# A change to a kernel

A Trainium2 kernel in raw Bass. Each change is traced through the code before it is run; then its result is given, and at the end why.

## The inputs

The reference program's inputs, by name, type and shape:

~~~text
x: float32 [1, 128, 256]
ctx_768: float32 [1, 12544, 192]
L0_xattn_Wq: float32 [256, 256]
L0_xattn_bq: float32 [256]
L0_xattn_Wk: float32 [192, 256]
L0_xattn_bk: float32 [256]
L0_xattn_Wv: float32 [192, 256]
L0_xattn_bv: float32 [256]
L0_xattn_W1: float32 [256, 512]
L0_xattn_b1: float32 [512]
L0_xattn_W2: float32 [512, 256]
L0_xattn_b2: float32 [256]
L0_attn_c_attn_w: float32 [256, 768]
L0_attn_c_attn_b: float32 [768]
L0_attn_c_proj_w: float32 [256, 256]
L0_attn_c_proj_b: float32 [256]
L0_ffn_Wg: float32 [256, 8]
L0_ffn_bg: float32 [8]
L0_ffn_W1: float32 [8, 256, 1024]
L0_ffn_b1: float32 [8, 1024]
L0_ffn_W2: float32 [8, 1024, 256]
L0_ffn_b2: float32 [8, 256]
L1_xattn_Wq: float32 [256, 1024]
L1_xattn_Wk: float32 [192, 1024]
L1_xattn_Wv: float32 [192, 1024]
L1_xattn_Wo: float32 [1024, 256]
L1_xattn_bo: float32 [256]
L1_attn_W: float32 [256, 256]
L1_ffn_router_kernel_DE: float32 [256, 8]
L1_ffn_kernel_gating_EDF: float32 [8, 256, 512]
L1_ffn_kernel_up_EDF: float32 [8, 256, 512]
L1_ffn_kernel_down_EFD: float32 [8, 512, 256]
~~~

## The kernel

This version passes the check below. Parts that the changes do not touch are left out, as marked.

~~~python
from contextlib import ExitStack
import numpy as np
import concourse.bass as bass
from concourse import mybir
F32 = mybir.dt.float32
F16 = mybir.dt.float16
ALU = mybir.AluOpType
ACT = mybir.ActivationFunctionType
AX = mybir.AxisListType
P = 128
EPS = 1e-5
H = 16
VS = 32.0
EXP_SHIFT = 8 * 0.6931471805599453
VS16 = float(np.array([VS, VS], np.float16).view(np.float32)[0])
class Settle:
    def __init__(self, engine, sem):
        self.engine, self.sem, self.n = engine, sem, 0
    def __call__(self, ins):
        self.n += 1
        ins.then_inc(self.sem, 1)
        self.engine.wait_ge(self.sem, self.n)
def bc(ap, axis, shape):
    return ap.unsqueeze(axis).to_broadcast(shape)
def by_rows(region, a, n):
    return region[:, 0:a * n].rearrange("p (a n) -> p a n", a=a)
def perceiver_kernel(nc, d, out):
    _, N_TOK, D = d["x"].shape
    _, M, C = d["ctx_768"].shape
    NE = d["L0_ffn_Wg"].shape[1]
# ... lines 31 to 33 left out
    NT = M // P
    CH = 7
    NCH = NT // CH
    assert NT % CH == 0
    CW = CH * C
    MAXC = 448
    MAXB = 2
    CLEN = CH * P
    assert CLEN == MAXB * MAXC
    CB = C - P
    NF, NF1 = F0 // P, F1 // P
    with ExitStack() as ctx:
        def sb(name, shape, dt):
            return ctx.enter_context(nc.sbuf_tensor(name, shape, dt))
        def sem(name):
            return ctx.enter_context(nc.semaphore(name))
# ... lines 50 to 68 left out
        W = sb("W", [P, 15680], F32)
# ... lines 70 to 83 left out
        ps = ctx.enter_context(nc.psum_tensor("ps", [P, 8, 512], F32))
        col_in = att[:, 0:P]
        bk_scaled = small[:, 234:236]
        def dram(name, shape, dt=F16):
            return nc.dram_tensor(name, shape, dt, kind="Internal").ap()
# ... lines 89 to 96 left out
        POOL_SPLITS = 4
        COLS_IN, TAIL_IN, GATE_IN = 6 * 16, 14 * 16, 16 * 16
        PROJ_IN = (3 * 16, 6 * 16)
        WV_IN = (2 * 16, 4 * 16)
        REST_IN = (3 * 16, 4 * 16)
        def exp0_in(e):
            return 32 * (e // 3 + 1)
        dve_own, pool_own = sem("dve_own"), sem("pool_own")
        constants, rows_blank, keys_const = sem("constants"), sem("rows_blank"), sem("keys_const")
        col_blank, ident16_made, cols_turned, cols_made = (
            sem(n) for n in ("col_blank", "ident16_made", "cols_turned", "cols_made"))
        ctx_hi_cast, ctx_split = sem("ctx_hi_cast"), sem("ctx_split")
        ab_turned, lo_turned = sem("ab_turned"), sem("lo_turned")
        hi_out, b_out, lo_out = (sem(n) for n in ("hi_out", "b_out", "lo_out"))
        ln_var, ln_rstd, ln_xn, ln_turned, ln_made = (
            sem(n) for n in ("ln_var", "ln_rstd", "ln_xn", "ln_turned", "ln_made"))
        q_projected, q_hi, q_low, q_placed = (sem(n) for n in ("q_projected", "q_hi", "q_low", "q_placed"))
        wk_scaled, wk_made, wv_made = sem("wk_scaled"), sem("wk_made"), sem("wv_made")
        max_scored, max_reduced, max_copied, max_merged, maxima_made, shift_made, shift_turned, rows_made = (
            sem(n) for n in ("max_scored", "max_reduced", "max_copied", "max_merged", "maxima_made", "shift_made",
                             "shift_turned", "rows_made"))
        keys_summed, keys_hi, keys_low = (sem(n) for n in ("keys_summed", "keys_hi", "keys_low"))
        values_summed, values_hi, values_made = (sem(n) for n in ("values_summed", "values_hi", "values_made"))
        values0_summed, values0_out = sem("values0_summed"), sem("values0_out")
        scored, exped, low_made, weighed, att_made = (
            sem(n) for n in ("scored", "exped", "low_made", "weighed", "att_made"))
        outT_made, outT_turned = sem("outT_made"), sem("outT_turned")
        tail_blank = sem("tail_blank")
        step_pe, step_act, step_dve = sem("step_pe"), sem("step_act"), sem("step_dve")
        gate_in, gate_exped, gate_made, gate_pr = (sem(n) for n in ("gate_in", "gate_exped", "gate_made", "gate_pr"))
        x_made = sem("x_made")
        hid_summed, hid_made, hid_act, exp_summed, exp_added = (
            sem(n) for n in ("hid_summed", "hid_made", "hid_act", "exp_summed", "exp_added"))
        CL, row = {}, 0
        for name, n in (("L0_xattn_bq", 2), ("L0_xattn_bk", 2), ("L0_xattn_bv", 2), ("L0_xattn_b1", 4),
                        ("L0_attn_c_attn_b", 4), ("L0_ffn_b1", NE * F0 // P)):
            CL[name] = row
            row += n
        BR = {name: n for n, name in enumerate(("L0_xattn_b2", "L0_attn_c_attn_b", "L0_attn_c_proj_b",
                                                "L1_xattn_bo", "L0_ffn_bg"))}
        def col(name, i):
            return cols[:, CL[name] + i:CL[name] + i + 1]
        def row_select(name):
            return ident[0:8, BR[name]:BR[name] + 1].to_broadcast([8, P])
        class XA:
            pass
        L0, L1 = XA(), XA()
        L0.n, L0.dh, L0.hp, L0.inner = 0, 16, 8, 256
        L0.wq, L0.wk, L0.wv = W[:, 0:512], W[:, 512:1024], W[:, 1024:1536]
        L0.wk16 = wv16[:, :, 256:512]
# ... lines 147 to 149 left out
        L0.dram = dram("keys0_hi", (256, M)), dram("keys0_low", (256, M))
        L0.every, L0.shift_rows = 8, slice(96, 128)
        L1.n, L1.dh, L1.hp, L1.inner = 1, 64, 2, 1024
        L1.wq, L1.wk = W[:, 0:2048], W[:, 2048:4096]
        L1.wv, L1.wo = stage[:, 0:2048], stage[:, 2048:4096]
        L1.wk16 = spare.rearrange("p (a n) -> p a n", a=4)
        L1.running = W[:, 7168:14336].bitcast(F16).rearrange("p (h k) -> p h k", h=H)
        L1.k_parts = ([p16_flat[:, n * CLEN:(n + 1) * CLEN] for n in range(4)]
                      + [W[:, 14784 + 448 * n:14784 + 448 * (n + 1)].bitcast(F16) for n in range(2)])
        L1.copied = [r.bitcast(F16) for r in (att[:, 0:448], att[:, 448:896], W[:, 14336:14784])]
        L1.dram = dram("keys1_hi", (1024, M)), dram("keys1_low", (1024, M))
        L1.every, L1.shift_rows = 4, slice(64, 96)
        for L in (L0, L1):
            L.nI = L.inner // P
            L.nB = NCH * L.nI
        L0.k0, L1.k0 = 0, L0.nB
        L0.gw, L1.gw = 256, 512
        L1.vw, L1.per_bank = 2 * L1.dh + 2, 3
        QUERIES = (1, 2)
        W1_OFF, W2_OFF, CA_OFF = 7616, 8640, 9664
        def wview(off, a, b):
            return W[:, off:off + a * b].rearrange("p (a b) -> p a b", a=a)
        def v_tile(n):
            w = 8 * L1.vw
            return v16[:, n % 2 * w:(n % 2 + 1) * w].rearrange("p (h c) -> p h c", h=8)
# ... lines 175 to 180 left out
        def turns_of(L):
            turns = [("ab", 0, 0), ("lo", 0, 0)] if L is L0 else []
            turns.append(("keys", 0, 0))
            for b in range(L.nB):
# ... lines 185 to 195 left out
        TURNS = (turns_of(L0), turns_of(L1))
        def is_direct(L, c, h):
            return (h + c) % L.every == 1
        N_RED, N_COP, N_MRG, PREV = {}, {}, {}, {}
        for L in (L0, L1):
            for c in range(NCH):
                for h in range(H):
                    begun = any((L.n, k, h) in N_COP for k in range(c))
                    if is_direct(L, c, h):
                        N_RED[L.n, c, h] = len(N_RED) + 1
                    else:
                        N_COP[L.n, c, h] = len(N_COP) + 1
                        if begun:
                            N_MRG[L.n, c, h] = len(N_MRG) + 1
                            PREV[L.n, c, h] = max(k for k in range(c) if (L.n, k, h) in N_COP)
        def n_max(L, c, h):
            return (L.n * NCH + c) * H + h + 1
        def k_part(L, b, part):
            return L.k_parts[2 * ((L.k0 + b) % 3) + part]
        def part_stores(L, c):
            last = L.k0 + (c + 1) * L.nI - 1
            return [16 * ((last - n) // 3 + 1) for n in range(3)]
# ... lines 218 to 222 left out
                return [(hi_out, n + 1), (b_out, n + 1)]
            if kind == "lo":
                return [(lo_out, n + 1)]
            if kind == "keys":
                return [(keys_low, L.k0 + n + 1)]
            if kind == "values":
                return [(values0_out, 2 * n + h + 1)]
            if is_direct(L, n, h):
                return [(max_reduced, N_RED[L.n, n, h])]
            return [(max_copied, N_COP[L.n, n, h])]
        KW0 = [r.bitcast(F16).rearrange("p (s k) -> p s k", s=8) for r in (stage[:, 0:3584], W[:, 1536:5120])]
        p_whole = [p16_flat.bitcast(F32), W[:, 5568:7616]]
        VW0 = L0.dh + 1
        VT0, VROW = H * VW0, CH * H * VW0 + 16
        VPARTS = ((0, 4), (4, CH))
        v_out = spare.bitcast(F32)
        v_in = [W[:, 11200 + n * VROW:11200 + (n + 1) * VROW] for n in range(2)]
        values_dram = dram("values0", (NCH, P, VROW), F32)
        O0_BANK, T0_BANK = 6, 7
        KW1 = [[W[:, o:o + 3584].bitcast(F16).rearrange("p (h k) -> p h k", h=8) for o in (7168 * n, 7168 * n + 3584)]
               for n in range(2)]
        V1_BANK, O1_BANK = 4, 5
        def n_scored1(g, t, j):
            return 2 * NT + (g * NT + t) * 2 + j + 1
        def out_cols(h):
            o = (h % L1.per_bank) * L1.vw
            return ps[:, O1_BANK + h // L1.per_bank, o:o + L1.vw]
        def p_split(part, b, j):
            o = (2 * part + b) * 1024 + j * 512
            return p16_flat[:, o:o + 512]
        EXPERT0 = (stage[:, 0:4096], W[:, 11200:15296], W[:, 0:4096])
        halves = [t[:, n * (M // 2):(n + 1) * (M // 2)].bitcast(F32) for n in range(2) for t in (ctxT_a_hi, ctxT_a_lo, ctxT_b)]
        EXPERT1 = [r[:, 0:3072] for r in halves] + [W[:, 0:3072], W[:, 3072:6144]]
        wa, wr = by_rows(W[:, 14336:14848], 2, D), by_rows(W[:, 14848:14864], 2, NE)
        sa_attT = scratch[:, 0:2 * P].rearrange("p (a q) -> p a q", a=2)
        ff_hT = scratch[:, 256:256 + 4 * P].rearrange("p (a q) -> p a q", a=4)
        qkT = scratch[:, 0:512].rearrange("p (a q) -> p a q", a=4)
        v_tok = scratch[:, 512:768]
        sa_spread = scratch[:, 768:768 + 2048].rearrange("p (h q) -> p h q", h=H)
        sa_probT = scratch[:, 768:768 + 2048].rearrange("p (h q) -> p h q", h=H)
        sa_prob = scratch[:, 2816:2816 + 2048].rearrange("p (h q) -> p h q", h=H)
        wT = scratch[0:8, 4480:4480 + P]
        hT2 = [scratch[:, 1024 * n:1024 * (n + 1)].rearrange("p (f q) -> p f q", f=NF) for n in range(2)]
# ... lines 266 to 274 left out
        D_AT, D_HID, D_SPREAD, D_CENTRED, D_PT, D_ATT, D_VCEN, D_VROWS = range(1, 9)
        def sync(sp):
            def load_blocks(s, region, src):
                a, n = src.shape[0] // P, src.shape[1]
                sp.dma_start(by_rows(region, a, n), src.rearrange("(a p) n -> p a n", p=P)).then_inc(s, 16)
            def load_split(s, region, src):
                n = src.shape[1]
                sp.dma_start(region[:, 0:n], src[0:P, :]).then_inc(s, 16)
                sp.dma_start(region[0:CB, n:2 * n], src[P:C, :]).then_inc(s, 16)
            ctx_dram = d["ctx_768"][0].rearrange("(p t) c -> p (t c)", p=P)
            def load_chunk(c):
                if c >= 3:
                    sp.wait_ge(ctx_hi_cast, c - 2)
                    sp.wait_ge(ctx_split, c - 2)
                sp.dma_start(ctx32[c % 3], ctx_dram[:, c * CW:(c + 1) * CW]).then_inc(ld_ctx[c % 3], 16)
            def store_keys(L, b):
                c, i = b // L.nI, b % L.nI
                n = L.k0 + b
                rows, ks = slice(i * P, (i + 1) * P), slice(c * CLEN, (c + 1) * CLEN)
                sp.wait_ge(keys_hi, n + 1)
                sp.dma_start(L.dram[0][rows, ks], k_part(L, b, 0)).then_inc(st_hi[n % 3], 16)
                sp.wait_ge(keys_low, n + 1)
                sp.dma_start(L.dram[1][rows, ks], k_part(L, b, 1)).then_inc(st_low[n % 3], 16)
            def wait_stores(L, c):
                for n, value in enumerate(part_stores(L, c)):
                    sp.wait_ge(st_hi[n], value)
                    sp.wait_ge(st_low[n], value)
            def load_keys0(c):
                wait_stores(L0, c)
                if c >= 2:
                    sp.wait_ge(scored, 2 * (c - 1) * CH)
                for r, part in enumerate((0, 1, 0)):
                    src = L0.dram[part][:, c * CLEN:(c + 1) * CLEN].rearrange("(s p) k -> p s k", p=32)
                    sp.dma_start(KW0[c % 2][32 * r:32 * (r + 1), :, :], src).then_inc(ld_keys[c % 2], 16)
            def store_values(c):
                for u, (a, b) in enumerate(VPARTS):
                    own = slice(a * VT0, b * VT0 if u == 0 else VROW)
                    sp.wait_ge(values0_out, 2 * c + u + 1)
                    sp.dma_start(values_dram[c, :, own], v_out[:, own]).then_inc(st_val[u], 16)
            def load_values0(c):
                for u in range(2):
                    sp.wait_ge(st_val[u], 16 * (c + 1))
                if c >= 2:
                    sp.wait_ge(weighed, (c - 1) * CH)
                sp.dma_start(v_in[c % 2], values_dram[c]).then_inc(ld_val[c % 2], 16)
            def load_keys1(n):
                g, c = n // NCH, n % NCH
                wait_stores(L1, c)
                if n >= 2:
                    sp.wait_ge(scored, n_scored1((n - 2) // NCH, ((n - 2) % NCH + 1) * CH - 1, 1))
                both, hi = KW1[n % 2]
                ks, rows = slice(c * CLEN, (c + 1) * CLEN), slice(g * 512, (g + 1) * 512)
                for dst, part in ((both[0:64, :, :], 0), (both[64:P, :, :], 1), (hi[0:64, :, :], 0)):
                    src = L1.dram[part][rows, ks].rearrange("(h p) k -> p h k", p=64)
                    sp.dma_start(dst, src).then_inc(ld_keys[n % 2], 16)
# ... lines 330 to 371 left out
            def load_expert0(e):
                region = EXPERT0[e % 3]
                load_blocks(ld_exp[e % 3], region[:, 0:2048], d["L0_ffn_W1"][e])
                load_blocks(ld_exp[e % 3], region[:, 2048:4096], d["L0_ffn_W2"][e])
            for c in range(2, NCH):
                load_keys0(c)
                load_values0(c)
            sp.wait_ge(scored, 2 * NT)
            load_expert0(0)
            load_expert0(2)
            sp.wait_ge(weighed, NT)
            load_expert0(1)
            for e in range(1, NE + 1):
# ... lines 385 to 395 left out
            def load_expert1(e):
                region = EXPERT1[e]
                load_blocks(ld_exp1[e], region[:, 0:1024], d["L1_ffn_kernel_gating_EDF"][e])
                load_blocks(ld_exp1[e], region[:, 1024:2048], d["L1_ffn_kernel_up_EDF"][e])
                load_blocks(ld_exp1[e], region[:, 2048:3072], d["L1_ffn_kernel_down_EFD"][e])
# ... lines 401 to 413 left out
            for n in range(2, 2 * NCH):
                load_keys1(n)
                if n == NCH + NCH // 2 + 2:
                    sp.wait_ge(values_summed, NT + NT // 2)
                    for e in range(3):
                        load_expert1(e)
            sp.wait_ge(scored, n_scored1(1, (NCH - 1) * CH - 1, 1))
            for e in (6, 7):
                load_expert1(e)
            sp.wait_ge(values_summed, 2 * NT)
            for e in (3, 4, 5):
                load_expert1(e)
# ... lines 426 to 430 left out
            def rsqrt_var(k):
                rstd = small[:, 8:9]
                pool.wait_ge(ln_var, k + 1)
                pool.tensor_tensor(rstd, rstd, minus_half[:, :], ALU.pow).then_inc(ln_rstd, 1)
            def split_weights16(w, dst, n):
                top, rest = w[:, 0:n], w[0:CB, n:2 * n]
                settle(pool.tensor_scalar(top, top, VS, None, ALU.mult))
                settle(pool.tensor_copy(dst[:, 0, :], top))
                settle(pool.tensor_tensor(dst[:, 1, :], top, dst[:, 0, :], ALU.subtract))
                settle(pool.tensor_scalar(rest, rest, VS, None, ALU.mult))
                settle(pool.tensor_copy(dst[0:CB, 2, :], rest))
                settle(pool.tensor_tensor(dst[0:CB, 3, :], rest, dst[0:CB, 2, :], ALU.subtract))
                return pool.tensor_copy(dst[CB:P, 2, :], rest)
# ... lines 444 to 537 left out
        def tensor(pe):
            def mm(out_, lhsT, rhs, start, stop, **kw):
                return pe.matmul(out_, lhsT, rhs, start=start, stop=stop, **kw)
            def turn_xn(k, bank):
                pe.wait_ge(ln_xn, k + 1)
                pe.transpose(ps[:, bank, 0:P], xn[:, 0:P], ident[:, :])
                pe.transpose(ps[:, bank, P:2 * P], xn[:, P:2 * P], ident[:, :]).then_inc(ln_turned, 1)
            def project_q(L):
                wq = by_rows(L.wq, 2, L.inner)
                pe.wait_ge(ld_w, PROJ_IN[L.n])
                pe.wait_ge(ln_made, 1 if L is L0 else 4)
                for i in range(L.nI):
                    o = ps[:, 7, i * P:(i + 1) * P] if L is L0 else ps[:, 6 + i // 4, i % 4 * P:(i % 4 + 1) * P]
                    for a in range(2):
                        ins = mm(o, wq[:, a, i * P:(i + 1) * P], xnT[:, a, :], a == 0, a == 1)
                    if L is L0 or i == L.nI - 1:
                        ins.then_inc(q_projected, 1)
            def turn_ab(c, slot):
                c16 = ctx16[c % 4]
                hi, b = (ps[:, 2 * slot + n, :].bitcast(F16) for n in range(2))
                pe.wait_ge(ctx_split, c + 1)
                for t in range(CH):
                    pe.transpose(hi[:, t * P:(t + 1) * P], c16[:, t, 0:P], ident16[:, :])
                for t in range(CH):
                    s = slice(t * P, (t + 1) * P)
                    pe.transpose(b[0:CB, s], c16[:, t, P:C], ident16[:, :])
                    ins = pe.transpose(b[CB:P, s], c16[:, t, C + P:2 * C], ident16[:, :])
                ins.then_inc(ab_turned, 1)
            def turn_lo(c, slot):
                lo = ps[:, 2 * slot, :].bitcast(F16)
                for t in range(CH):
                    ins = pe.transpose(lo[:, t * P:(t + 1) * P], ctx16[c % 4][:, t, C:C + P], ident16[:, :])
                ins.then_inc(lo_turned, 1)
# ... lines 571 to 587 left out
            def score_maxima(L, c, h, slot):
                b = c * L.nI + h // L.hp
                pe.wait_ge(keys_hi, L.k0 + b + 1)
                hs = slice(h * P, (h + 1) * P)
                for n in range(MAXB):
                    ins = mm(ps[:, 2 * slot + n, 0:MAXC], q_max[:, hs],
                             k_part(L, b, 0)[:, n * MAXC:(n + 1) * MAXC], True, True)
                ins.then_inc(max_scored, 1)
            def value_products(o, ks, vs):
                mm(o, ctxT_a_hi[:, ks], wv16[:, 0, vs], True, False)
                mm(o, ctxT_a_hi[:, ks], wv16[:, 1, vs], False, False)
                mm(o, ctxT_a_lo[:, ks], wv16[:, 0, vs], False, False)
                mm(o, ctxT_b[:, ks], wv16[:, 2, vs], False, False)
                return mm(o, ctxT_b[:, ks], wv16[:, 3, vs], False, True)
            def values0(c, u, slot):
                pe.wait_ge(wv_made, 1)
                a, b = VPARTS[u]
                for t in range(a, b):
                    k = c * CH + t
                    ins = value_products(ps[:, 2 * slot + (t - a) // 2, (t - a) % 2 * L0.gw:((t - a) % 2 + 1) * L0.gw],
                                         slice(k * P, (k + 1) * P), slice(0, L0.gw))
                ins.then_inc(values0_summed, 1)
            def first_pass(L):
                for i, (kind, n, h) in enumerate(TURNS[L.n]):
                    for left in turn_left(L, i - 4):
                        pe.wait_ge(*left)
                    if i == 3:
                        pe.wait_ge(q_low, 4) if L is L1 else pe.wait_ge(q_hi, 2)
                    if kind == "ab":
                        turn_ab(n, i % 4)
# ... lines 618 to 624 left out
                    elif kind == "values":
                        values0(n, h, i % 4)
                    else:
                        if n == 0:
                            pe.wait_ge(q_hi, h // L.hp + 1 if L is L0 else 4)
                        score_maxima(L, n, h, i % 4)
                pe.wait_ge(shift_made, L.n + 1)
                bank = O0_BANK if L is L0 else O1_BANK
                mm(ps[L.shift_rows, bank, 0:P], shift_pair, ident[:, :], True, True).then_inc(shift_turned, 1)
            def score0(t, j):
                n, c = 2 * t + j, t // CH
                bank = n % 3 * 2
                if n >= 3:
                    pe.wait_ge(exped, n - 2)
                if t % CH == 0 and j == 0:
                    pe.wait_ge(ld_keys[c % 2], 48 * (c // 2 + 1))
                own = slice(t % CH * P, (t % CH + 1) * P)
                for i in range(4):
                    s = 4 * j + i
                    ins = mm(ps[:, bank + i // 2, i % 2 * 256:(i % 2 + 1) * 256], KW0[c % 2][:, s, own],
                             q_one[:, s * 256:(s + 1) * 256], True, True)
                ins.then_inc(scored, 1)
            def weigh0(t):
                c = t // CH
                pe.wait_ge(exped, 2 * t + 2)
                if t % CH == 0:
                    pe.wait_ge(ld_val[c % 2], 16 * (c // 2 + 1))
                for k in range(4):
                    for i in range(4):
                        h = 4 * k + i
                        v0 = t % CH * VT0 + h * VW0
                        ins = mm(ps[32 * i:32 * (i + 1), O0_BANK, k * P:(k + 1) * P], v_in[c % 2][:, v0:v0 + 32],
                                 p_whole[t % 2][:, h * P:(h + 1) * P], t == 0 and k == 0, t == NT - 1,
                                 skip_group_check=True)
                ins.then_inc(weighed, 1)
            def attend0():
                first_pass(L0)
                pe.wait_ge(keys_const, 1)
                pe.wait_ge(q_placed, 1)
                pe.wait_ge(rows_made, 1)
                for t in range(NT + 1):
                    if t < NT:
                        for j in range(2):
                            score0(t, j)
                    if t:
                        weigh0(t - 1)
                pe.wait_ge(outT_made, 1)
                for k in range(4):
                    ins = pe.transpose(ps[:, T0_BANK, k * P:(k + 1) * P], att[:, 512 + k * P:512 + (k + 1) * P],
                                       ident[:, :])
                ins.then_inc(outT_turned, 1)
            def score1(g, t, j):
                i, n = (g * NT + t) * 2 + j, g * NCH + t // CH
                bank = i % 4
                if i >= 4:
                    pe.wait_ge(low_made, i - 3)
                if t % CH == 0 and j == 0:
                    pe.wait_ge(ld_keys[n % 2], 48 * (NCH // 2) + 48 * (n // 2 + 1))
                own = slice(t % CH * P, (t % CH + 1) * P)
                both, hi = KW1[n % 2]
                for k in range(4):
                    hh = 4 * j + k
                    qs = slice((8 * g + hh) * P, (8 * g + hh + 1) * P)
                    o = ps[:, bank, k * P:(k + 1) * P]
                    mm(o, both[:, hh, own], q_one[:, qs], True, False)
                    ins = mm(o, hi[:, hh, own], q_two[:, qs], False, True)
                ins.then_inc(scored, 1)
            def weigh1(g, t):
                i, b = g * NT + t, t % 2
                pe.wait_ge(exped, n_scored1(g, t, 1))
                pe.wait_ge(values_made, i + 1)
                pe.wait_ge(low_made, 2 * i + 2)
                if t == 0 and g:
                    pe.wait_ge(att_made, 2)
                v4 = v_tile(i)
                kw = dict(skip_group_check=True)
                for h in range(8):
                    o = out_cols(h)
                    hh = slice(h % 4 * P, (h % 4 + 1) * P)
                    mm(o, p_split(0, b, h // 4)[:, hh], v4[:, h, :], t == 0 and h % L1.per_bank == 0, False, **kw)
                    ins = mm(o[:, 0:L1.dh + 2], p_split(1, b, h // 4)[:, hh], v4[:, h, 0:L1.dh + 2], False,
                             t == NT - 1, **kw)
                ins.then_inc(weighed, 1)
            def attend1():
                first_pass(L1)
                pe.wait_ge(wv_made, 2)
                pe.wait_ge(keys_const, 3)
                for g in range(2):
                    for t in range(NT + 1):
                        if t < NT:
                            if g or t:
                                pe.wait_ge(values_made, g * NT + t)
                            value_products(ps[:, V1_BANK, 0:L1.gw], slice(t * P, (t + 1) * P),
                                           slice(g * L1.gw, (g + 1) * L1.gw)).then_inc(values_summed, 1)
                            if g == 0 and t == 0:
                                pe.wait_ge(q_placed, 2)
                                pe.wait_ge(rows_made, 2)
                            for j in range(2):
                                score1(g, t, j)
                        if t:
                            weigh1(g, t - 1)
            pe.wait_ge(constants, 1)
            pe.wait_ge(ld_bias, COLS_IN)
            pe.transpose(ps[:, 7, 0:P], col_in, ident[:, :]).then_inc(cols_turned, 1)
            pe.wait_ge(cols_made, 1)
            pe.wait_ge(ident16_made, 1)
            attend0()
            pe.wait_ge(att_made, 1)
            pe.wait_ge(ld_bias, TAIL_IN)
            pe.wait_ge(ld_w2, REST_IN[0])
            for i in range(2):
                ins = pe.transpose(ps[:, 0, i * P:(i + 1) * P], att[:, i * P:(i + 1) * P], ident[:, :])
            ins.then_inc(step_pe, 1)
            pe.wait_ge(step_dve, D_AT)
# ... lines 739 to 804 left out
            def down0(e):
                b = e % 2
                w2 = by_rows(EXPERT0[e % 3][:, 2048:4096], NF, D)
                pe.wait_ge(hid_made, 2 * (e + 1))
                if e >= 2:
                    pe.wait_ge(exp_added, e - 1)
                for f in range(NF):
                    ins = mm(ps[:, 6 + b, 0:D], hT2[b][:, f, :], w2[:, f, :], f == 0, f == NF - 1)
                ins.then_inc(exp_summed, 1)
# ... lines 814 to 851 left out
            def hidden1(e):
                b = e % 2
                region = EXPERT1[e]
                pe.wait_ge(ld_exp1[e], 48)
                if e >= 2:
                    pe.wait_ge(hid_made, 2 * NE + e - 1)
                for o, w in ((ps[:, 2 + 2 * b, :], by_rows(region[:, 0:1024], 2, F1)),
                             (ps[:, 3 + 2 * b, :], by_rows(region[:, 1024:2048], 2, F1))):
                    for f in range(NF1):
                        for a in range(2):
                            ins = mm(o[:, f * P:(f + 1) * P], w[:, a, f * P:(f + 1) * P], xnT[:, a, :], a == 0, a == 1)
                    ins.then_inc(hid_summed, 1)
            def down1(e):
                b = e % 2
                wdn = by_rows(EXPERT1[e][:, 2048:3072], NF1, D)
                pe.wait_ge(hid_made, 2 * NE + e + 1)
                if e >= 2:
                    pe.wait_ge(exp_added, NE + e - 1)
                for f in range(NF1):
                    ins = mm(ps[:, 6 + b, 0:D], fuse[b][:, f, :], wdn[:, f, :], f == 0, f == NF1 - 1)
                ins.then_inc(exp_summed, 1)
# ... lines 873 to 877 left out
        def scalar(act):
            def exp(out_, in_, scale=1.0):
                return act.activation(out_, in_, ACT.Exp, scale=scale)
            def copy_xnT(k, bank):
                act.wait_ge(ln_turned, k + 1)
                act.copy(xnT[:, :, :], ps[:, bank, 0:2 * P].rearrange("p (a b) -> p a b", a=2)).then_inc(ln_made, 1)
            def cast_chunk(c):
                act.wait_ge(ld_ctx[c % 3], 16 * (c // 3 + 1))
                if c >= 4:
                    act.wait_ge(lo_turned, c - 3)
                act.copy(ctx16[c % 4][:, :, 0:C],
                         ctx32[c % 3].rearrange("p (t c) -> p t c", t=CH)).then_inc(ctx_hi_cast, 1)
            def keys_out(L, b, slot):
# ... lines 891 to 897 left out
                if L is L0:
                    i = b % L.nI
                    ins = act.activation(dst, src, ACT.Identity, bias=bk_scaled[:, i:i + 1])
                else:
                    ins = act.copy(dst, src)
                ins.then_inc(keys_hi, 1)
            def copy_maxima(L, c, h, slot):
                src = ps[:, 2 * slot:2 * slot + 2, 0:MAXC]
                act.wait_ge(max_scored, n_max(L, c, h))
                if m := N_MRG.get((L.n, c, h)):
                    if m > 3:
                        act.wait_ge(max_merged, m - 3)
                    dst = L.copied[m % 3]
                else:
                    dst = L.running[:, h, :]
                act.copy(dst.rearrange("p (n k) -> p n k", n=MAXB), src).then_inc(max_copied, 1)
            def first_pass(L):
                for i, (kind, n, h) in enumerate(TURNS[L.n]):
                    if kind == "ab":
                        if n + 2 < NCH:
                            cast_chunk(n + 2)
                        act.wait_ge(ab_turned, n + 1)
                        act.copy(ctxT_a_hi[:, n * CLEN:(n + 1) * CLEN],
                                 ps[:, i % 4 * 2, :].bitcast(F16)[:, 0:CLEN]).then_inc(hi_out, 1)
                    elif kind == "keys":
                        keys_out(L, n, i % 4)
                    elif kind == "max" and not is_direct(L, n, h):
                        copy_maxima(L, n, h, i % 4)
            def attend0():
                first_pass(L0)
                for t in range(NT):
                    for j in range(2):
                        n = 2 * t + j
                        act.wait_ge(scored, n + 1)
                        if t >= 2:
                            act.wait_ge(weighed, t - 1)
                        exp(p_whole[t % 2][:, j * 1024:(j + 1) * 1024].rearrange("p (b k) -> p b k", b=2),
                            ps[:, n % 3 * 2:n % 3 * 2 + 2, :], 1.0 / VS).then_inc(exped, 1)
            def attend1():
                first_pass(L1)
                for n, value in enumerate(part_stores(L1, NCH - 1)):
                    act.wait_ge(st_hi[n], value)
                    act.wait_ge(st_low[n], value)
                for g in range(2):
                    for t in range(NT):
                        i = g * NT + t
                        for j in range(2):
                            bank = (2 * i + j) % 4
                            act.wait_ge(scored, n_scored1(g, t, j))
                            if i >= 2:
                                act.wait_ge(weighed, NT + i - 1)
                            exp(p_split(0, t % 2, j), ps[:, bank, :], 1.0 / VS)
                            exp(ps[:, bank, :], ps[:, bank, :], 1.0 / VS).then_inc(exped, 1)
            def copy_attT(n, dst, bank, value):
                nb = -(-n // 4)
                w = min(n, 4) * P
                act.wait_ge(step_pe, value)
                return act.copy(dst.rearrange("p (b i) q -> p b (i q)", b=nb), ps[:, bank:bank + nb, 0:w])
            def gate(k, second):
                act.wait_ge(gate_pr, 1 if k == 0 else 2)
                exp(g_pr, g_pr).then_inc(gate_exped, 1)
                if second:
                    act.wait_ge(gate_pr, 3)
                    exp(g_pr, g_pr).then_inc(gate_exped, 1)
            act.wait_ge(cols_turned, 1)
            act.copy(cols[:, :], ps[:, 7, 0:P]).then_inc(cols_made, 1)
            cast_chunk(0)
            cast_chunk(1)
            copy_xnT(0, 6)
            attend0()
            copy_xnT(1, 0)
            act.wait_ge(step_pe, PE_V)
            act.copy(v_tok, ps[:, 2, 0:D]).then_inc(step_act, 1)
            act.wait_ge(step_dve, D_CENTRED)
            exp(sa_prob, sa_prob).then_inc(step_act, 1)
            act.wait_ge(step_pe, PE_PT)
            act.copy(sa_probT[:, 0:8, :].rearrange("p (b j) q -> p b (j q)", b=2), ps[:, 0:2, :]).then_inc(step_act, 1)
            copy_attT(2, sa_attT, 5, PE_AT2).then_inc(step_act, 1)
            copy_xnT(2, 0)
            gate(0, False)
            act.wait_ge(step_pe, PE_WT)
            act.copy(wT, ps[0:8, 2, 0:P]).then_inc(step_act, 1)
            def gelu0(e):
                b = e % 2
                for k in range(NF // 4):
                    act.wait_ge(hid_summed, 2 * e + k + 1)
                    if e >= 2:
                        act.wait_ge(exp_summed, e - 1)
                    for j in range(4):
                        f = 4 * k + j
                        ins = act.activation(hT2[b][:, f, :], ps[:, 2 + 2 * b + k, j * P:(j + 1) * P],
                                             ACT.Gelu_apprx_tanh, bias=col("L0_ffn_b1", e * NF + f))
                    ins.then_inc(hid_made, 1)
# ... lines 991 to 994 left out
            wk_b = L1.wk[0:CB, 1024:2048]
            act.activation(L1.wk16[:, 0, :], L1.wk[:, 0:1024], ACT.Copy, scale=VS)
            act.activation(L1.wk16[0:CB, 2, :], wk_b, ACT.Copy, scale=VS)
            act.activation(L1.wk16[CB:P, 2, :], wk_b, ACT.Copy, scale=VS).then_inc(wk_scaled, 1)
            copy_xnT(3, 6)
            act.wait_ge(q_projected, 3)
# ... lines 1001 to 1003 left out
            for j in range(2):
                rows = slice(64 * j, 64 * (j + 1))
                act.activation(by_head[rows, :, :, j, :], q4[rows], ACT.Copy, scale=0.125).then_inc(q_hi, 1)
            attend1()
            copy_attT(8, attT1, 1, PE_AT3).then_inc(step_act, 1)
            copy_xnT(4, 0)
            act.wait_ge(step_dve, D_VCEN)
            exp(prob, prob).then_inc(step_act, 1)
            act.wait_ge(step_pe, PE_VT)
            act.copy(probT, ps[:, 2, 0:P])
            act.copy(va_rows, ps[0:1, 2, P:4 * P]).then_inc(step_act, 1)
            copy_xnT(5, 0)
            gate(1, True)
# ... lines 1017 to 1022 left out
        def vector(dve):
            settle = Settle(dve, dve_own)
            def ts(out_, a, s1, s2, op0, op1=None):
                if op1 is None:
                    return dve.tensor_scalar(out_, a, s1, None, op0)
                return dve.tensor_scalar(out_, a, s1, s2, op0, op1)
            def tt(out_, a, b, op):
                return dve.tensor_tensor(out_, a, b, op)
            def layernorm(k):
                stats, mv, rstd = small[:, 0:6], small[:, 6:8], small[:, 8:9]
                settle(dve.bn_stats(stats, x[:, :]))
                settle(dve.bn_aggr(mv, stats))
                ts(rstd, mv[:, 1:2], EPS, None, ALU.add).then_inc(ln_var, 1)
                dve.wait_ge(ln_rstd, k + 1)
                ts(xn[:, :], x[:, :], mv[:, 0:1], rstd, ALU.subtract, ALU.mult).then_inc(ln_xn, 1)
            def residual(bank, value, n):
                dve.wait_ge(step_pe, value)
                tt(x[:, :], ps[:, bank, 0:D], x[:, :], ALU.add).then_inc(x_made, 1)
                dve.wait_ge(x_made, n)
            def split_chunk(c):
                whole = ctx32[c % 3].rearrange("p (t c) -> p t c", t=CH)
                dve.wait_ge(ld_ctx[c % 3], 16 * (c // 3 + 1))
                dve.wait_ge(ctx_hi_cast, c + 1)
                tt(ctx16[c % 4][:, :, C:2 * C], whole, ctx16[c % 4][:, :, 0:C], ALU.subtract).then_inc(ctx_split, 1)
            def keys_low_out(L, b, slot):
                n = L.k0 + b
# ... lines 1049 to 1053 left out
                if L is L0:
                    i = b % L.nI
                    ins = dve.scalar_tensor_tensor(out=low, in0=src, scalar=bk_scaled[:, i:i + 1], in1=hi,
                                                   op0=ALU.add, op1=ALU.subtract)
                else:
                    ins = tt(low, src, hi, ALU.subtract)
                ins.then_inc(keys_low, 1)
            def merge(L, c, h):
                m = N_MRG[L.n, c, h]
                dve.wait_ge(max_copied, N_COP[L.n, c, h])
                if before := N_MRG.get((L.n, PREV[L.n, c, h], h)):
                    dve.wait_ge(max_merged, before)
                tt(L.running[:, h, :], L.running[:, h, :], L.copied[m % 3], ALU.max).then_inc(max_merged, 1)
            def first_pass(L):
                turns = TURNS[L.n]
                settle(dve.memset(mpart, -3e38))
                for i in range(len(turns) + 2):
                    kind, n, h = turns[i] if i < len(turns) else ("end", 0, 0)
                    if kind == "ab":
                        if n + 2 < POOL_SPLITS:
# ... lines 1074 to 1097 left out
                for _ in range(4):
                    w //= 2
                    settle(tt(L.running[:, :, 0:w], L.running[:, :, 0:w], L.running[:, :, w:2 * w], ALU.max))
                dve.tensor_reduce(mpart[:, :, 4], L.running[:, :, 0:w], AX.X, ALU.max).then_inc(maxima_made, 1)
                dve.wait_ge(maxima_made, L.n + 1)
                settle(dve.tensor_reduce(mx_all, mpart, AX.X, ALU.max))
                settle(ts(mx_all, mx_all, -1.0 / VS, EXP_SHIFT, ALU.mult, ALU.add))
                settle(dve.tensor_copy(shift_hi, mx_all))
                dve.tensor_copy(shift_pair[:, 0:H], shift_hi)
                tt(shift_pair[:, H:2 * H], mx_all, shift_hi, ALU.subtract).then_inc(shift_made, 1)
                rows, bank = L.shift_rows, O0_BANK if L is L0 else O1_BANK
                dve.wait_ge(shift_turned, L.n + 1)
                dve.wait_ge(rows_blank, 2 * L.n + 1)
                tt((q_one if L is L0 else q_two)[rows, :].rearrange("p (h q) -> p h q", h=H),
                   bc(ps[rows, bank, 0:P], 1, [32, H, P]), bc(by16[rows, :], 2, [32, H, P]), ALU.mult).then_inc(rows_made, 1)
            def place_q0():
                dve.wait_ge(q_projected, 2)
                for g in range(2):
                    settle(ts(qT[:, g, :], ps[:, 7, g * P:(g + 1) * P], col("L0_xattn_bq", g), 0.25, ALU.add, ALU.mult))
                    settle(dve.tensor_copy(q_part[:, g, :], qT[:, g, :]))
                    tt(q_rest[:, g, :], qT[:, g, :], q_part[:, g, :], ALU.subtract)
                    tt(q_max[:, g * 1024:(g + 1) * 1024].rearrange("p (h q) -> p h q", h=8),
                       bc(q_part[:, g, :], 1, [P, 8, P]), bc(head16[:, :], 2, [P, 8, P]), ALU.mult).then_inc(q_hi, 1)
            def values0_copy(c, u, slot):
                a, b = VPARTS[u]
                src = ps[:, 2 * slot:2 * slot + 2, :].rearrange("p b (h c) -> p (b h) c", c=L0.dh)
                dst = v_out[:, a * VT0:b * VT0].rearrange("p (h c) -> p h c", c=VW0)
                dve.wait_ge(values0_summed, 2 * c + u + 1)
                if c:
                    dve.wait_ge(st_val[u], 16 * c)
                dve.tensor_copy(dst[:, :, 0:L0.dh], src[:, 0:(b - a) * H, :]).then_inc(values0_out, 1)
            def split_values1(i):
                v4 = v_tile(i)
                vp = ps[:, V1_BANK, 0:L1.gw].rearrange("p (h c) -> p h c", h=8)
                dve.wait_ge(values_summed, i + 1)
                if i >= 2:
                    dve.wait_ge(weighed, NT + i - 1)
                dve.tensor_copy(v4[:, :, 0:L1.dh], vp).then_inc(values_hi, 1)
                dve.wait_ge(values_hi, i + 1)
                tt(v4[:, :, L1.dh + 2:L1.vw], vp, v4[:, :, 0:L1.dh], ALU.subtract).then_inc(values_made, 1)
            def normalise0():
                dve.wait_ge(weighed, NT)
                dve.tensor_copy(att[:, 512:1024], ps[:, O0_BANK, :]).then_inc(outT_made, 1)
                dve.wait_ge(outT_turned, 1)
                o = ps[:, T0_BANK, :].rearrange("p (h c) -> p h c", h=H)
                inv = small[:, 16:32]
                settle(ts(inv, o[:, :, L0.dh], VS, None, ALU.mult))
                settle(dve.reciprocal(inv, inv))
                tt(att[:, 0:D].rearrange("p (h c) -> p h c", h=H), o[:, :, 0:L0.dh], bc(inv, 2, [P, H, L0.dh]),
                   ALU.mult).then_inc(att_made, 1)
            def normalise1(g):
                dh, vw, gw, per = L1.dh, L1.vw, L1.gw, L1.per_bank
                inv = small[:, 224:232]
                dve.wait_ge(weighed, NT + (g + 1) * NT)
                for h0 in range(0, 8, per):
                    nh = min(per, 8 - h0)
                    o = ps[:, O1_BANK + h0 // per, 0:nh * vw].rearrange("p (h c) -> p h c", h=nh)
                    a = att[:, g * gw + h0 * dh:g * gw + (h0 + nh) * dh].rearrange("p (h c) -> p h c", h=nh)
                    i = inv[:, h0:h0 + nh]
                    ts(i, o[:, :, dh], VS, None, ALU.mult)
                    settle(dve.tensor_copy(a, o[:, :, 0:dh]))
                    dve.reciprocal(i, i)
                    settle(tt(a, o[:, :, dh + 2:vw], a, ALU.add))
                    ins = tt(a, a, bc(i, 2, [P, nh, dh]), ALU.mult)
                ins.then_inc(att_made, 1)
                dve.wait_ge(att_made, g + 2)
            def attend0():
                first_pass(L0)
                dve.memset(bias_rows, 0.0).then_inc(tail_blank, 1)
                normalise0()
            def attend1():
                first_pass(L1)
                for g in range(2):
                    for t in range(NT):
                        i = g * NT + t
                        split_values1(i)
                        for j in range(2):
                            dve.wait_ge(exped, n_scored1(g, t, j))
                            tt(p_split(1, t % 2, j), ps[:, (2 * i + j) % 4, :], p_split(0, t % 2, j),
                               ALU.subtract).then_inc(low_made, 1)
                    normalise1(g)
            def gate(k, bank, second):
                mxe, tot, rank = small[:, 256:257], small[:, 257:258], small[:, 264:272]
                grid, eq = small[:, 272:336], small[:, 336:400]
                g3, q3 = (t.rearrange("p (e j) -> p e j", e=NE) for t in (grid, eq))
                logits = ps[:, bank, 0:NE]
                dve.wait_ge(gate_in, k + 1)
                settle(dve.tensor_reduce(mxe, logits, AX.X, ALU.max))
                ts(g_pr, logits, mxe, None, ALU.subtract).then_inc(gate_pr, 1)
                dve.wait_ge(gate_exped, k + 1)
                settle(dve.tensor_reduce(tot, g_pr, AX.X, ALU.add))
                settle(dve.reciprocal(tot, tot))
                settle(ts(g_pr, g_pr, tot, None, ALU.mult))
                pj, pe_ = bc(g_pr, 1, [P, NE, NE]), bc(g_pr, 2, [P, NE, NE])
                tt(g3, pj, pe_, ALU.is_gt)
                settle(tt(q3, pj, pe_, ALU.is_equal))
                settle(tt(q3, q3, lower[:, :, :], ALU.mult))
                settle(tt(g3, g3, q3, ALU.add))
                settle(dve.tensor_reduce(rank, g3, AX.X, ALU.add))
                last = ts(rank, rank, 1.5, None, ALU.is_lt)
                if second:
                    settle(dve.tensor_reduce(mxe, g_pr, AX.X, ALU.max))
                    ts(g_pr, g_pr, mxe, None, ALU.subtract).then_inc(gate_pr, 1)
                    dve.wait_ge(gate_exped, 3)
                else:
                    settle(last)
                settle(tt(g_w, g_pr, rank, ALU.mult))
                settle(dve.tensor_reduce(tot, g_w, AX.X, ALU.add))
                if not second:
                    settle(ts(tot, tot, 1e-6, None, ALU.add))
                settle(dve.reciprocal(tot, tot))
                ts(g_w, g_w, tot, None, ALU.mult).then_inc(gate_made, 1)
                dve.wait_ge(gate_made, k + 1)
            def add_expert(e, first):
                b = e % 2
                dve.wait_ge(exp_summed, first + e + 1)
                dve.scalar_tensor_tensor(out=x[:, :], in0=ps[:, 6 + b, 0:D], scalar=g_w[:, e:e + 1], in1=x[:, :],
                                         op0=ALU.mult, op1=ALU.add).then_inc(exp_added, 1)
                dve.wait_ge(exp_added, first + e + 1)
# ... lines 1217 to 1236 left out
            for n in range(4):
                ins = ts(qkT[:, n, :], ps[:, 1, n * P:(n + 1) * P], col("L0_attn_c_attn_b", n),
                         0.25 if n < 2 else 1.0, ALU.add, ALU.mult)
            settle(ins)
            for i in range(2):
                ins = tt(sa_spread[:, 8 * i:8 * i + 8, :], bc(qkT[:, i, :], 1, [P, 8, P]),
                         bc(head16[:, :], 2, [P, 8, P]), ALU.mult)
            ins.then_inc(step_dve, 1)
# ... lines 1245 to 1248 left out
            settle(dve.tensor_reduce(mx4, sch, AX.X, ALU.max))
            tt(sa_prob.rearrange("p (b j) q -> p b j q", b=4), sch, bc(mx4, 3, [P, 4, 4, P]),
               ALU.subtract).then_inc(step_dve, 1)
            dve.wait_ge(step_act, A_EXP)
# ... lines 1253 to 1257 left out
            dve.wait_ge(step_pe, PE_AV)
            tt(att[:, 0:D].rearrange("p (h d) -> p h d", h=H), ps[:, 4, 0:D].rearrange("p (h d) -> p h d", h=H),
               bc(tot, 2, [P, H, 16]), ALU.mult).then_inc(step_dve, 1)
            residual(6, PE_PR, 2)
# ... lines 1262 to 1307 left out
            for e in range(NE):
# ... lines 1309 to 1311 left out
                if e >= 2:
                    dve.wait_ge(exp_summed, NE + e - 1)
                tt(fuse[b].rearrange("p f q -> p (f q)"), ps[:, 3 + 2 * b, :], sig[b], ALU.mult).then_inc(hid_made, 1)
                if e:
                    add_expert(e - 1, NE)
# ... lines 1317 to 1323 left out
_OUTS = [((1, 128, 256), "float32")]
def kernel(**inputs):
# ... lines 1326 to 1331 left out
    for name in inputs:
        a = _np.ascontiguousarray(inputs[name])
        arrays[f"in_{name}_dram"] = a
        args[name] = nc.dram_tensor(f"in_{name}_dram", a.shape, _mybir.dt.from_np(a.dtype), kind="ExternalInput").ap()
    shape, dtype = _OUTS[0]
    out = nc.dram_tensor("out_0_dram", shape, _mybir.dt.from_np(_np.dtype(dtype)), kind="ExternalOutput").ap()
# ... lines 1338 to 1341 left out
~~~

## The check

Each version is built for the chip and then run in the instruction-level simulator with its race detector on. The run must end, and the outputs must be finite and agree with the reference within bounds. A version can fail by a data race, a semaphore race, a deadlock, NaN or inf, wrong values, a read of memory that it has not written, or a refusal by the build. The simulator fills memory that was never written with NaN and refuses most reads of bytes that still belong to an earlier tile.

## Change 1, to the kernel above

~~~diff
--- before.py
+++ after.py
@@ -116,7 +116,8 @@
             sem(n) for n in ("max_scored", "max_reduced", "max_copied", "max_merged", "maxima_made", "shift_made",
                              "shift_turned", "rows_made"))
         keys_summed, keys_hi, keys_low = (sem(n) for n in ("keys_summed", "keys_hi", "keys_low"))
-        values_summed, values_hi, values_made = (sem(n) for n in ("values_summed", "values_hi", "values_made"))
+        values_summed, values_hi, values_hi_act, values_made = (
+            sem(n) for n in ("values_summed", "values_hi", "values_hi_act", "values_made"))
         values0_summed, values0_out = sem("values0_summed"), sem("values0_out")
         scored, exped, low_made, weighed, att_made = (
             sem(n) for n in ("scored", "exped", "low_made", "weighed", "att_made"))
@@ -241,7 +242,11 @@
         O0_BANK, T0_BANK = 6, 7
         KW1 = [[W[:, o:o + 3584].bitcast(F16).rearrange("p (h k) -> p h k", h=8) for o in (7168 * n, 7168 * n + 3584)]
                for n in range(2)]
-        V1_BANK, O1_BANK = 4, 5
+        O1_BANK = 5
+        def s_bank(i):
+            return ps[:, i % 3, :]
+        def v_bank(i):
+            return ps[:, 3 + i % 2, 0:L1.gw]
         def n_scored1(g, t, j):
             return 2 * NT + (g * NT + t) * 2 + j + 1
         def out_cols(h):
@@ -675,9 +680,8 @@
                 ins.then_inc(outT_turned, 1)
             def score1(g, t, j):
                 i, n = (g * NT + t) * 2 + j, g * NCH + t // CH
-                bank = i % 4
-                if i >= 4:
-                    pe.wait_ge(low_made, i - 3)
+                if i >= 3:
+                    pe.wait_ge(low_made, i - 2)
                 if t % CH == 0 and j == 0:
                     pe.wait_ge(ld_keys[n % 2], 48 * (NCH // 2) + 48 * (n // 2 + 1))
                 own = slice(t % CH * P, (t % CH + 1) * P)
@@ -685,7 +689,7 @@
                 for k in range(4):
                     hh = 4 * j + k
                     qs = slice((8 * g + hh) * P, (8 * g + hh + 1) * P)
-                    o = ps[:, bank, k * P:(k + 1) * P]
+                    o = s_bank(i)[:, k * P:(k + 1) * P]
                     mm(o, both[:, hh, own], q_one[:, qs], True, False)
                     ins = mm(o, hi[:, hh, own], q_two[:, qs], False, True)
                 ins.then_inc(scored, 1)
@@ -712,9 +716,10 @@
                 for g in range(2):
                     for t in range(NT + 1):
                         if t < NT:
-                            if g or t:
-                                pe.wait_ge(values_made, g * NT + t)
-                            value_products(ps[:, V1_BANK, 0:L1.gw], slice(t * P, (t + 1) * P),
+                            i = g * NT + t
+                            if i >= 2:
+                                pe.wait_ge(values_made, i - 1)
+                            value_products(v_bank(i), slice(t * P, (t + 1) * P),
                                            slice(g * L1.gw, (g + 1) * L1.gw)).then_inc(values_summed, 1)
                             if g == 0 and t == 0:
                                 pe.wait_ge(q_placed, 2)
@@ -941,13 +946,19 @@
                 for g in range(2):
                     for t in range(NT):
                         i = g * NT + t
+                        if i % 2:
+                            act.wait_ge(values_summed, i + 1)
+                            if i >= 2:
+                                act.wait_ge(weighed, NT + i - 1)
+                            act.copy(v_tile(i)[:, :, 0:L1.dh],
+                                     v_bank(i).rearrange("p (h c) -> p h c", h=8)).then_inc(values_hi, 1)
                         for j in range(2):
-                            bank = (2 * i + j) % 4
+                            bank = s_bank(2 * i + j)
                             act.wait_ge(scored, n_scored1(g, t, j))
                             if i >= 2:
                                 act.wait_ge(weighed, NT + i - 1)
-                            exp(p_split(0, t % 2, j), ps[:, bank, :], 1.0 / VS)
-                            exp(ps[:, bank, :], ps[:, bank, :], 1.0 / VS).then_inc(exped, 1)
+                            exp(p_split(0, t % 2, j), bank, 1.0 / VS)
+                            exp(bank, bank, 1.0 / VS).then_inc(exped, 1)
             def copy_attT(n, dst, bank, value):
                 nb = -(-n // 4)
                 w = min(n, 4) * P
@@ -1128,12 +1139,15 @@
                 dve.tensor_copy(dst[:, :, 0:L0.dh], src[:, 0:(b - a) * H, :]).then_inc(values0_out, 1)
             def split_values1(i):
                 v4 = v_tile(i)
-                vp = ps[:, V1_BANK, 0:L1.gw].rearrange("p (h c) -> p h c", h=8)
-                dve.wait_ge(values_summed, i + 1)
-                if i >= 2:
-                    dve.wait_ge(weighed, NT + i - 1)
-                dve.tensor_copy(v4[:, :, 0:L1.dh], vp).then_inc(values_hi, 1)
-                dve.wait_ge(values_hi, i + 1)
+                vp = v_bank(i).rearrange("p (h c) -> p h c", h=8)
+                if i % 2 == 0:
+                    dve.wait_ge(values_summed, i + 1)
+                    if i >= 2:
+                        dve.wait_ge(weighed, NT + i - 1)
+                    dve.tensor_copy(v4[:, :, 0:L1.dh], vp).then_inc(values_hi, 1)
+                    dve.wait_ge(values_hi, i // 2 + 1)
+                else:
+                    dve.wait_ge(values_hi_act, i // 2 + 1)
                 tt(v4[:, :, L1.dh + 2:L1.vw], vp, v4[:, :, 0:L1.dh], ALU.subtract).then_inc(values_made, 1)
             def normalise0():
                 dve.wait_ge(weighed, NT)
@@ -1173,7 +1187,7 @@
                         split_values1(i)
                         for j in range(2):
                             dve.wait_ge(exped, n_scored1(g, t, j))
-                            tt(p_split(1, t % 2, j), ps[:, (2 * i + j) % 4, :], p_split(0, t % 2, j),
+                            tt(p_split(1, t % 2, j), s_bank(2 * i + j), p_split(0, t % 2, j),
                                ALU.subtract).then_inc(low_made, 1)
                     normalise1(g)
             def gate(k, bank, second):
~~~

### Trace

1. Hunks in order.
- Semaphores: `values_hi_act` is added beside `values_hi`.
- Banks: `V1_BANK` (4) is dropped. `s_bank(i)` is bank i%3 (0 to 2), `v_bank(i)` is bank 3+i%2, and `O1_BANK` stays 5.
- `score1`: the reuse distance falls from 4 to 3, with a wait on `low_made` of i-2.
- PE `attend1`: value products go to `v_bank(i)`, with a wait on `values_made` of i-1 from i=2.
- ACT `attend1`: for odd i it copies the high part into `v_tile(i)` and increments `values_hi`. The exps use `s_bank`.
- DVE `split_values1`: even i copies as before and waits `values_hi` at i//2+1. Odd i waits `values_hi_act` at i//2+1.
- DVE `attend1`: the subtraction reads `s_bank(2*i+j)`.

2. Do the new banks collide with the output accumulators? `out_cols(h)` uses 5+h//3, so h=0..7 gives banks 5, 6 and 7. Scores use 0, 1, 2 and values use 3, 4, so the sets are disjoint. `L1.gw` is 512 fp32, exactly one 2 KiB bank, so a value product stays inside one bank.

3. Is a score bank overwritten too early? Flat score 3 writes bank 0, last used by score 0. `pe.wait_ge(low_made, i - 2)` asks for 1, which the DVE subtraction of score 0 posts. That subtraction itself waits `exped` at `n_scored1(0, 0, 0)`, that is 2*NT+1, after both ACT reads. Score 4 asks for 2, score 5 for 3. The distance matches three banks.

4. Is a value bank overwritten too early? Product 2 writes bank 3, last used by product 0. `pe.wait_ge(values_made, i - 1)` asks for 1, posted by the subtraction of i=0. Product 3 asks for 2. That covers the DVE read, and for odd tiles the ACT read as well if the DVE subtraction truly follows the ACT copy.

5. Are banks 3 and 4 free at the start of `attend1`? PE has waited `shift_made` 2 in `first_pass`. DVE posts it after the reductions, with `merge` waiting on `max_copied`. Parts of DVE `first_pass` are left out, so full coverage of every last reader is not visible. The former product 0 used bank 4 under the same waits, and bank 3 was also written by a score, under more waits. No fault can be shown from the printed lines here.

6. Is the ACT copy legal? `act.copy` from PSUM into SBUF is an allowed ScalarE path, and the target view is [P, 8, 64] on both sides. ACT writes only columns 0..63 of each head in `v_tile(i)`. The overwrite of tile i-2 is guarded by `act.wait_ge(weighed, NT + i - 1)` for i=3 onwards. For i=1 no earlier L1 reader of that tile exists.

7. Who posts `values_hi_act`? Its occurrences in the diff are the declaration and `dve.wait_ge(values_hi_act, i // 2 + 1)`. The ACT copy, where the matching increment would be expected, ends with `.then_inc(values_hi, 1)`. The name is new in this diff, so the unchanged left-out lines cannot increment it. Its value stays 0.

8. Run by hand.
- DVE i=0: waits `values_summed` 1, copies, `values_hi` becomes 1, wait for 1 passes, the subtraction posts `values_made` 1. Then `exped` 2*NT+1 and 2*NT+2 lead to `low_made` 1 and 2.
- DVE i=1: takes the else branch and waits `values_hi_act` at 1. With the semaphore at 0 it never proceeds.
- ACT i=1: waits `values_summed` 2. Product 1 has no `values_made` wait, so this arrives. The copy raises `values_hi` to 2 in the usual order, then the exps of scores 2 and 3 run.
- PE: products 0 and 1, scores 0 to 3 (score 3 needs `low_made` 1), `weigh1(0, 0)` (needs `exped` for t=0, `values_made` 1, `low_made` 2), product 2 (`values_made` 1), score 4 (`low_made` 2). Score 5 needs `low_made` 3, which only DVE at i=1 would post. PE stops.
- ACT at i=2 gets `weighed` NT+1 from `weigh1(0, 0)`, runs the exp of score 4, and stops waiting for score 5.
- DVE, PE and ACT are then all stopped. The later SP loads wait on `scored` values that do not come.

9. Could some other order release DVE? DVE's i=1 wait names a semaphore with no producer, so timing cannot help. The middle trips (i=2, with `values_hi` at 2) and the last trip are never reached.

10. Is `values_hi` itself sound? Two engines now increment it. ACT's increment for i=1 depends on product 1 and on the scores of t=0, which depend on DVE only through `rows_made`, ahead of `split_values1(0)`. Hence nothing orders it after DVE's wait for 1 at i=0. In principle ACT's increment could meet that wait before DVE's copy completes, and DVE would then subtract an unwritten high part. In a usual run ACT first does four 512-column exps, so DVE's own increment comes first. This is a genuine semaphore race, though its harm depends on the schedule. A detector that judges order alone could report it when ACT posts, shortly before everything halts.

11. The faults weigh as follows. The missing producer of `values_hi_act` stops DVE at i=1 on every schedule, and PE and ACT follow within one tile. The unordered second producer of `values_hi` comes from the same misdirected increment and is the rival report. The forecast is a deadlock, with a semaphore race as the second possibility.

Verdict before the run: it deadlocks (chance of passing: 1 in 100).

### Result

The version failed with a semaphore race.

~~~text
SemaphoreRace: Activation (I-20131) increments semaphore 172:values_hi from 1 to 2 and is not ordered after DVE (I-23924)'s wait for it >= 1, which can be met by DVE (I-23922) (incremented it to 1) and also by this update: on hardware the wait may pass after either.
~~~

## Trying a fix

Step 10 found it; step 7 names the line: Activation I-20131, raising semaphore 172 `values_hi` from 1 to 2, is the ACT copy of odd tiles, able to meet the DVE wait that I-23922 serves. The repair has to post that copy on `values_hi_act`, which also supplies the missing producer.

~~~diff
--- before.py
+++ after.py
@@ -952,5 +952,5 @@
                                 act.wait_ge(weighed, NT + i - 1)
                             act.copy(v_tile(i)[:, :, 0:L1.dh],
-                                     v_bank(i).rearrange("p (h c) -> p h c", h=8)).then_inc(values_hi, 1)
+                                     v_bank(i).rearrange("p (h c) -> p h c", h=8)).then_inc(values_hi_act, 1)
                         for j in range(2):
                             bank = s_bank(2 * i + j)
~~~

Each semaphore then has one producer, and both counts reach `i // 2 + 1` at tile `i`. Before its copy of tile i+2, ACT waits for the weighing of tile i, which follows the DVE subtraction, so reuse of the value tile is ordered as well. The remaining risk is an earlier reader of banks 3 or 4 hidden in left-out lines, now that value products start there; the `shift_made` wait probably covers it. Chance of passing: 93 in 100.

The patched version passed the check.

The pass confirms that redirecting the one increment removes both the race and the starved wait, though the patched version was not run on a chip. The patch cures the fault, adds no extra ordering, and keeps the three score banks, the two value banks and the ACT copy of odd tiles. The forecast's remark on earlier readers of banks 3 and 4 was a guess at left-out lines; the run reported no fault there.

## Why change 1 failed

The message reports an increment that the wait did not count and that could still meet it. Such an increment is safe when ordered after the wait, or after the increments that the wait counted; ACT's was ordered after neither. Before the change DVE alone incremented `values_hi`, so its program order supplied this.

On a chip, an early pass would let DVE subtract a high part that it has not finished writing. By the code, DVE would also block at i=1 (not run).

The trace in hindsight. Steps 7 and 10 found the misdirected increment and both of its effects. Step 11 put the missing producer first because it "stops DVE at i=1 on every schedule", and left the race as the rival report. The harm of the race depends on the schedule, but the absence of an ordering does not.

Step 8 already showed the order of events: the ACT copy raised `values_hi` to 2, and only afterwards, in its own program order, did ACT stop to wait for score 5. Step 10 noted that a detector judging order "could report it when ACT posts, shortly before everything halts". Its remark that DVE's own increment comes first in a usual run does not order the two.

Step 10 is too narrow where it says that the scores of t=0 depend on DVE "only through `rows_made`". PE also waits for DVE's `shift_made` in `first_pass`, among others. DVE posts that ahead of `split_values1(0)` too, so it does not order ACT's increment after DVE's wait or its own increment, and the conclusion of step 10 stands.

To carry over. When a change splits one semaphore's work between two engines, list for each semaphore every increment and every wait. A misdirected increment can both starve one wait and race with another, and the race can be reported when the increment executes, before the starved wait stops the run.
